# A change to a kernel

A Trainium2 kernel in raw Bass. Each change is traced through the code before it is run; then its result is given, and at the end why.

## The inputs

From the reference program:

~~~python
kernel_name = 'mk_xattn_ffn_d1_seqx_r4_c83f6c'
~~~

The reference program's inputs, by name, type and shape:

~~~text
x: float32 [8, 256, 256]
ctx_1024: float32 [8, 120, 256]
mask_BxS2_bf1: bool [8, 120]
L0_xattn_Wq: float32 [256, 256]
L0_xattn_bq: float32 [256]
L0_xattn_Wkv: float32 [256, 512]
L0_xattn_bkv: float32 [512]
L0_xattn_Wp: float32 [256, 256]
L0_xattn_bp: float32 [256]
L0_ffn_ln1_g: float32 [256]
L0_ffn_ln1_b: float32 [256]
L0_ffn_w1: float32 [1024, 256]
L0_ffn_b1: float32 [1024]
L0_ffn_ln2_g: float32 [1024]
L0_ffn_ln2_b: float32 [1024]
L0_ffn_w2: float32 [256, 1024]
L0_ffn_b2: float32 [256]
~~~

## The kernel

This version passes the check below. Parts that the changes do not touch are left out, as marked.

~~~python
from contextlib import ExitStack
import concourse.bass as bass
from concourse import mybir
ALU = mybir.AluOpType
ACT = mybir.ActivationFunctionType
F32 = mybir.dt.float32
BF16 = mybir.dt.bfloat16
F16 = mybir.dt.float16
I32 = mybir.dt.int32
U8 = mybir.dt.uint8
X = mybir.AxisListType.X
P = 128
LN_EPS = 1e-5
CLIP = 1e-5
ROUND = 1.5 * 2.0 ** 23
SHIFT = 1536.0
MASKED = 2.0 ** 126
RSQRT_MAGIC = 1597463007.0
def xattn_ffn(nc, x, ctxT, mask, maskT, Wq, bqT, Wkv, bkT, bv, Wp, bp, g1, b1n, w1T, b1, g2, b2n, w2T, b2, out):
    B, T, D = x.shape
    S = ctxT.shape[2]
    HID = w1T.shape[1]
    HD = 16
    H = D // HD
    NT = T // P
    NK = D // P
    NH = HID // P
    HPM = P // HD
    CH = 4
    NC = H // CH
    NG = H // 2
    HC = HID // 512
    PARTS = ((0, 0), (0, 1), (0, 2), (1, 0), (1, 1), (2, 0))
    R = len(PARTS)
    QK = R * HD
    VW = HD + 1
    ctx = ExitStack()
    with ctx:
        sb = lambda name, shape, dt=F32: ctx.enter_context(nc.sbuf_tensor(name, shape, dt))
        ps = lambda name: ctx.enter_context(nc.psum_tensor(name, [P, 512], F32))
        sem = lambda name: ctx.enter_context(nc.semaphore(name))
        wq = sb("wq", [P, NK, D])
        wkv = sb("wkv", [P, NK, 2 * D])
        wp = sb("wp", [P, NK, D])
        w1q = sb("w1q", [P, NK, HID], BF16)
        w2q = sb("w2q", [P, NH, D], BF16)
        wraw = sb("wraw", [P, 2, NK * HID])
        wtmp = sb("wtmp", [P, NK * HID])
        wsum = sb("wsum", [P, 2])
        wmean = sb("wmean", [P, 2])
        wscale = sb("wscale", [P, 2])
        wmean127 = sb("wmean127", [P, 2])
# ... lines 53 to 55 left out
        bv_row = sb("bv_row", [P, D])
        bp_row = sb("bp_row", [P, D])
        b2_row = sb("b2_row", [P, D])
        g1_row = sb("g1_row", [P, D])
        b1n_row = sb("b1n_row", [P, D])
        g2_row = sb("g2_row", [P, HID])
        b2n_row = sb("b2n_row", [P, HID])
        b1_f = sb("b1_f", [1, 2, HID])
        b1_part = sb("b1_part", [1, 3, HID], BF16)
        b1s = sb("b1s", [R, HID], BF16)
# ... lines 66 to 72 left out
        ones = sb("ones", [P, P])
        sel = sb("sel", [2 * H, H, S], BF16)
        x_raw = [sb(f"x_raw{p}", [P, NT, D]) for p in range(2)]
        xb = [sb(f"xb{p}", [P, NT, D]) for p in range(2)]
        cT = [sb(f"cT{p}", [P, NK, S]) for p in range(2)]
        xn = sb("xn", [P, NT, D])
# ... lines 79 to 86 left out
        kst = [sb(f"kst{p}", [QK + 1, H, S], BF16) for p in range(2)]
        q_spill = [nc.dram_tensor(f"q_spill{p}", [3, D, T], BF16, kind="Internal").ap() for p in range(2)]
        k_spill = [nc.dram_tensor(f"k_spill{p}", [3, D, S], BF16, kind="Internal").ap() for p in range(2)]
# ... lines 90 to 98 stand in the diff
        pT = sb("pT", [S, H, T])
        rden = sb("rden", [P, NT, H])
        o_sb = sb("o_sb", [P, NT, D])
        oT = sb("oT", [P, NT, NK, P])
        x1 = [sb(f"x1_{p}", [P, NT, D]) for p in range(2)]
# ... lines 104 to 112 stand in the diff
        deq1 = sb("deq1", [P, NT])
        inv1 = sb("inv1", [P, NT])
# ... lines 115 to 122 left out
        negmu = sb("negmu", [P, NT])
        usq = sb("usq", [P, NT])
        var3 = sb("var3", [P, NT])
        rs3 = sb("rs3", [P, NT])
        tmp3 = sb("tmp3", [P, NT])
        nb3 = sb("nb3", [P, NT])
# ... lines 129 to 135 left out
        sc = [ps("ps_sc0"), ps("ps_sc1")]
        pv = ps("pv")
        pg = [ps("pg0"), ps("pg1")]
        pa = ps("pa")
# ... lines 140 to 146 stand in the diff
        s_b1s = sem("s_b1s")
        s_const = sem("s_const")
        s_pset = sem("s_pset")
        s_vset = sem("s_vset")
        s_wabs = sem("s_wabs")
        s_wtot = sem("s_wtot")
# ... lines 153 to 159 stand in the diff
        s_xnT = sem("s_xnT")
        s_q_ps = sem("s_q_ps")
# ... lines 162 to 164 left out
        s_v = sem("s_v")
# ... lines 166 to 168 left out
        s_stok = sem("s_stok")
        s_max = sem("s_max")
        s_mch = sem("s_mch")
        s_mT_ps = sem("s_mT_ps")
        s_mT = sem("s_mT")
# ... lines 174 to 181 left out
        s_x1 = sem("s_x1")
# ... lines 183 to 187 left out
        s_q1b = sem("s_q1b")
        s_g1 = sem("s_g1")
        s_gelu = sem("s_gelu")
        s_mu = sem("s_mu")
# ... lines 192 to 200 left out
        s_deq = sem("s_deq")
        s_y = sem("s_y")
        s_out = sem("s_out")
        def wait(eng, s, value):
# ... lines 205 to 237 stand in the diff
            def load(b, p):
                wait(sp, s_xn, 1 * (b - 1))
                wait(sp, s_xb, 1 * (b - 1))
                sp.dma_start(x_raw[p][:, :, :], x[b].rearrange("(t p) d -> p t d", p=P)).then_inc(s_x[p], 16)
                wait(sp, s_kv_ps, 1 * (b - 1))
                sp.dma_start(cT[p][:, :, :], ctxT[b].rearrange("(k p) s -> p k s", p=P)).then_inc(s_c[p], 16)
            def stack(b, p):
                wait(sp, s_stack[p], NSTACK * 8 * (b - p))
                sp.wait_ge(s_split, 8 * b + 4)
# ... lines 247 to 259 left out
            def store(b):
                for t in range(NT):
                    sp.wait_ge(s_y, NT * b + t + 1)
                    sp.dma_start(out[b, t * P:(t + 1) * P, :], y[:, t, :]).then_inc(s_out, 16)
# ... lines 264 to 305 stand in the diff
            def build(ins, n):
                ins.then_inc(s_const, 1)
# ... lines 308 to 318 left out
            for half in range(2):
                build(nc.gpsimd.affine_select(out=sel[:, :, :], in_=sel[:, :, :], compare_op=ALU.not_equal, fill=1.0,
                                              base=-H * half, pattern=[[-1, H], [0, S]], channel_multiplier=1), 11 + half)
# ... lines 322 to 337 stand in the diff
                nc.gpsimd.tensor_tensor(xb[p][:, :, :], x_raw[p][:, :, :],
                                        bp_row[:, :].rearrange("p (o d) -> p o d", o=1).to_broadcast([P, NT, D]),
                                        ALU.add).then_inc(s_xb, 1)
            def split(b, p):
                wait(pool, s_spill[1 - p], 16 * (b + p))
                c = Chain(pool, s_split, 8, b)
                for s, n, f, rest, parts in ((s_qf, NK, q_f, q_rest, q_part), (s_kf, NK, k_f, k_rest, k_part)):
                    pool.wait_ge(s, n * (b + 1))
                    c.step(nc.gpsimd.tensor_scalar(parts[:, 0], f[:, :, :], 1.0, 0.0, ALU.mult, ALU.add))
                    c.step(nc.gpsimd.tensor_tensor(rest[:, :, :], f[:, :, :], parts[:, 0], ALU.subtract))
                    c.step(nc.gpsimd.tensor_scalar(parts[:, 1], rest[:, :, :], 1.0, 0.0, ALU.mult, ALU.add))
                    c.step(nc.gpsimd.tensor_tensor(parts[:, 2], rest[:, :, :], parts[:, 1], ALU.subtract))
                c.end()
            def scale_parts(b):
                pool.wait_ge(s_q1h, b + 1)
                wait(pool, s_q1T, NT * b)
                c = Chain(pool, s_scale1, 4, b)
                wide = lambda a, n: a.rearrange("p (t o) -> p t o", o=1).to_broadcast([P, NT, n])
                c.step(nc.gpsimd.tensor_scalar(s_part[:, :, 0:3], wide(inv1[:, :], 3), 1.0, 0.0, ALU.mult, ALU.add))
                c.step(nc.gpsimd.tensor_tensor(rest1[:, :], inv1[:, :], s_part[:, :, 0], ALU.subtract))
                c.step(nc.gpsimd.tensor_scalar(s_part[:, :, 3:5], wide(rest1[:, :], 2), 1.0, 0.0, ALU.mult, ALU.add))
# ... lines 359 to 364 stand in the diff
                                        b2_row[:, :].rearrange("p (o d) -> p o d", o=1).to_broadcast([P, NT, D]),
                                        ALU.add).then_inc(s_x1b, 1)
            def gain(b, t):
                pool.wait_ge(s_xh, NT * b + t + 1)
                wait(pool, s_q2h, NT * b)
                nc.gpsimd.tensor_tensor(hh[:, t, :], u[:, t, :], g2_row[:, :], ALU.mult).then_inc(s_gain, 1)
            def quantise(b, t):
                pool.wait_ge(s_hh, 5 * (NT * b + t + 1))
# ... lines 373 to 394 stand in the diff
                act.wait_ge(s_xnT_ps, b + 1)
                nc.scalar.activation(xnT[:, :, :].rearrange("p k t -> p (k t)"), pa[:, :], ACT.Copy).then_inc(s_xnT, 1)
            def queries(b):
                act.wait_ge(s_q_ps, b + 1)
                wait(act, s_split, 8 * b)
                for m in range(NK):
                    nc.scalar.activation(q_f[:, m, :], pa[:, m * T:(m + 1) * T], ACT.Identity,
                                         bias=bq_col[:, m:m + 1], scale=HD ** -0.5).then_inc(s_qf, 1)
            def keys(b):
                act.wait_ge(s_kv_ps, b + 1)
                wait(act, s_split, 8 * b)
                for m in range(NK):
                    nc.scalar.activation(k_f[:, m, :], pb[:, m * S:(m + 1) * S], ACT.Identity,
                                         bias=bk_col[:, m:m + 1]).then_inc(s_kf, 1)
# ... lines 409 to 425 left out
            def gelu(b, t):
                for c in range(HC):
                    act.wait_ge(s_g1, HC * (NT * b + t) + c + 1)
                    if c == 0:
                        wait(act, s_gain, NT * b)
                    nc.scalar.activation(u[:, t, c * 512:(c + 1) * 512], pg[c][:, :], ACT.Gelu,
                                         scale=deq1[:, t:t + 1], accum_out=usum[:, t, c:c + 1]).then_inc(s_gelu, 1)
            def squares(b, t):
                act.wait_ge(s_mu, NT * b + t + 1)
                wait(act, s_usq, NT * b + t)
                nc.scalar.activation(junk[:, :], u[:, t, :], ACT.Square, bias=negmu[:, t:t + 1],
                                     accum_out=usq[:, t:t + 1]).then_inc(s_usq, 1)
            def normalise_hidden(b, t):
# ... lines 439 to 446 stand in the diff
                    for t in range(NT):
# ... lines 448 to 469 stand in the diff
                pe.wait_ge(s_xn, b + 1)
                wait(pe, s_qf, NK * b)
                for t in range(NT):
                    for k in range(NK):
                        last = nc.tensor.transpose(pa[:, k * T + t * P:k * T + (t + 1) * P],
                                                   xn[:, t, k * P:(k + 1) * P], ident[:, :])
                last.then_inc(s_xnT_ps, 1)
            def queries(b):
                pe.wait_ge(s_xnT, b + 1)
                for m in range(NK):
                    for k in range(NK):
                        last = nc.tensor.matmul(pa[:, m * T:(m + 1) * T], wq[:, k, m * P:(m + 1) * P],
                                                xnT[:, k, :], start=(k == 0), stop=(k == NK - 1))
# ... lines 483 to 489 stand in the diff
                                                cT[p][:, k, :], start=(k == 0), stop=(k == NK - 1))
                for k in range(NK):
# ... lines 492 to 502 stand in the diff
                        pe.wait_ge(s_max, NC * NT * b + n - 1)
                    for j in range(CH):
                        last = nc.tensor.matmul(sc[n % 2][:, j * S:(j + 1) * S],
                                                qst[p][:, c * CH + j, t * P:(t + 1) * P], kst[p][:, c * CH + j, :],
                                                start=True, stop=True)
# ... lines 508 to 514 stand in the diff
                                        ident_bf[:, :]).then_inc(s_mT_ps, 1)
            def key_scores(b, p, g):
                if g == 0:
                    pe.wait_ge(s_mT, b + 1)
                if g < 2:
                    pe.wait_ge(s_max, NC * NT * (b + 1) - 1 + g)
                else:
                    pe.wait_ge(s_exp, NG * b + g - 1)
                for j in range(2):
                    h = 2 * g + j
                    dst = sc[g % 2][0:S, j * T:(j + 1) * T]
                    nc.tensor.matmul(dst, kst[p][0:QK, h, :], qst[p][0:QK, h, :], start=True, stop=False)
                    last = nc.tensor.matmul(dst, sel[:, h, :], mT[:, :], start=False, stop=True)
                last.then_inc(s_sT, 1)
            def values(b, p, t, g):
                pe.wait_ge(s_exp, NG * b + g + 1)
                if g == 0:
                    pe.wait_ge(s_v, b + 1)
                    wait(pe, s_o, NT * b + t)
                for h in (2 * g, 2 * g + 1):
                    last = nc.tensor.matmul(pv[:, h * VW:(h + 1) * VW], pT[:, h, t * P:(t + 1) * P], vaug[p][:, h, :],
                                            start=True, stop=True)
# ... lines 537 to 545 stand in the diff
                    last = nc.tensor.transpose(pb[:, k * P:(k + 1) * P], o_sb[:, t, k * P:(k + 1) * P], ident[:, :])
                last.then_inc(s_oT_ps, 1)
                pe.wait_ge(s_oT, NT * b + t + 1)
                for k in range(NK):
                    last = nc.tensor.matmul(pb[:, 256:256 + D], oT[:, t, k, :], wp[:, k, :],
# ... lines 551 to 556 stand in the diff
                    wait(pe, s_q2b, NT * b)
                else:
                    pe.wait_ge(s_q1b, 2 * (NT * b + t))
# ... lines 560 to 564 left out
                pe.wait_ge(s_q1b, 2 * (NT * b + t + 1))
                for c in range(HC):
                    cols = slice(c * 512, (c + 1) * 512)
                    if t == 0:
                        wait(pe, s_y, NT * b)
                    else:
                        pe.wait_ge(s_gelu, HC * (NT * b + t - 1) + c + 1)
                    for k in range(NK):
                        nc.tensor.matmul(pg[c][:, :], q1b[:, t, k, :], w1q[:, k, cols], start=(k == 0), stop=False)
# ... lines 574 to 581 stand in the diff
                    last = nc.tensor.transpose(pf[:, k * P // 2:(k + 1) * P // 2].bitcast(F16),
# ... lines 583 to 671 stand in the diff
                nc.vector.reciprocal(rden[:, t, :], acc[:, :, HD]).then_inc(s_rden, 1)
                dve.wait_ge(s_rden, NT * b + t + 1)
                nc.vector.tensor_tensor(o_sb[:, t, :].rearrange("p (h d) -> p h d", h=H), acc[:, :, 0:HD],
                                        rden[:, t, :].rearrange("p (h o) -> p h o", o=1).to_broadcast([P, H, HD]),
                                        ALU.mult).then_inc(s_o, 1)
            def first_residual(b, p, t):
                dve.wait_ge(s_wp, NT * b + t + 1)
# ... lines 679 to 696 stand in the diff
                c.step(nc.vector.tensor_reduce(amax1[:, :], h1[:, :, :], X, ALU.max, apply_absolute_value=True))
                c.step(nc.vector.tensor_scalar(amax1[:, :], amax1[:, :], CLIP, None, ALU.max))
                c.step(nc.vector.reciprocal(sc1[:, :], amax1[:, :]))
                c.step(nc.vector.tensor_scalar(sc1[:, :], sc1[:, :], 127.0, None, ALU.mult))
                wait(dve, s_gelu, HC * NT * b)
                c.step(nc.vector.tensor_scalar(deq1[:, :], amax1[:, :], wmean127[:, 0:1], None, ALU.mult))
                wait(dve, s_scale1, 4 * b)
                c.step(nc.vector.tensor_scalar(inv1[:, :], sc1[:, :], wscale[:, 0:1], None, ALU.mult))
                c.end()
                wait(dve, s_q1T, NT * b)
                for t in range(NT):
                    last = nc.vector.tensor_scalar(q1h[:, t, :], h1[:, t, :], sc1[:, t:t + 1], SHIFT,
                                                   ALU.mult, ALU.add)
                last.then_inc(s_q1h, 1)
            def hidden_stats(b):
                for t in range(NT):
                    dve.wait_ge(s_gelu, HC * (NT * b + t + 1))
                    nc.vector.tensor_scalar(negmu[:, t:t + 1], usum[:, t, 0:1], usum[:, t, 1:2], -1.0 / HID,
# ... lines 715 to 726 stand in the diff
                c = Chain(dve, s_hh, 5 * NT, b)
                c.k = 5 * t
                c.step(nc.vector.tensor_tensor(hh[:, t, :], hh[:, t, :], b2n_row[:, :], ALU.add))
                c.step(nc.vector.tensor_reduce(amax2[:, t:t + 1], hh[:, t, :], X, ALU.max, apply_absolute_value=True))
                c.step(nc.vector.tensor_scalar(amax2[:, t:t + 1], amax2[:, t:t + 1], CLIP, None, ALU.max))
                c.step(nc.vector.reciprocal(deq2[:, t:t + 1], amax2[:, t:t + 1]))
                wait(dve, s_q2h, NT * b)
                c.step(nc.vector.tensor_scalar(sc2[:, t:t + 1], deq2[:, t:t + 1], 127.0, None, ALU.mult))
            def second_T(b, t):
                dve.wait_ge(s_q2T, NT * b + t + 1)
                wait(dve, s_g2, NT * b)
                nc.vector.tensor_scalar(q2b[:, t].rearrange("p k t -> p (k t)"), pf[:, :].bitcast(F16), -SHIFT, None,
# ... lines 739 to 804 stand in the diff
    from concourse import mybir as _mybir
# ... lines 806 to 830 left out
~~~

## The check

Each version is built for the chip and then run in the instruction-level simulator with its race detector on. The run must end, and the outputs must be finite and agree with the reference within bounds. A version can fail by a data race, a semaphore race, a deadlock, NaN or inf, wrong values, a read of memory that it has not written, or a refusal by the build. The simulator fills memory that was never written with NaN and refuses most reads of bytes that still belong to an earlier tile. The race detector takes semaphore waits and drains, with what follows from them, as order. Queue order serves between TensorE's matmuls and transposes, except in the row-tile case below; on another engine it does not order a compute instruction's write after an earlier compute instruction's read, whatever the distance. It also counts as data races, when nothing orders them, two engines on one PSUM bank and 32-partition quadrant, reads included; two matmuls from different row tiles of one tiling mode into one bank and quadrant; and two Pool instructions in which different Q7 cores both read or both write the same 16 partitions, the cores being counted from each operand's start partition. A wait on an engine's compute instruction covers its earlier compute instructions. Most reads of SBUF or PSUM bytes last written under another tensor's name are refused, padding included.

## Change 1, to the kernel above

~~~diff
--- before.py
+++ after.py
@@ -90,9 +90,9 @@
         vaug = [sb(f"vaug{p}", [S, H, VW]) for p in range(2)]
         st1 = sb("st1", [P, NT, 6])
         mv1 = sb("mv1", [P, NT, 2])
-        var1 = sb("var1", [P, NT])
-        rs1 = sb("rs1", [P, NT])
-        tmp1 = sb("tmp1", [P, NT])
+        var12 = sb("var12", [P, 2 * NT])
+        rs12 = sb("rs12", [P, 2 * NT])
+        tmp12 = sb("tmp12", [P, 2 * NT])
         negm = sb("negm", [P, NT, H])
         m_part = sb("m_part", [P, NT, 2 * H], BF16)
         mT = sb("mT", [2 * H, T], BF16)
@@ -104,9 +104,6 @@
         x1b = sb("x1b", [P, NT, D])
         st2 = sb("st2", [P, NT, 6])
         mv2 = sb("mv2", [P, NT, 2])
-        var2 = sb("var2", [P, NT])
-        rs2 = sb("rs2", [P, NT])
-        tmp2 = sb("tmp2", [P, NT])
         h1 = sb("h1", [P, NT, D])
         amax1 = sb("amax1", [P, NT])
         sc1 = sb("sc1", [P, NT])
@@ -140,7 +137,9 @@
         pb = ps("pb")
         pf = ps("pf")
         s_wproj = sem("s_wproj")
-        s_rows = sem("s_rows")
+        s_attn_rows = sem("s_attn_rows")
+        s_ffn_rows = sem("s_ffn_rows")
+        s_wp_in = sem("s_wp_in")
         s_wraw = [sem("s_w1raw"), sem("s_w2raw")]
         s_mask = sem("s_mask")
         s_b1 = sem("s_b1")
@@ -153,7 +152,9 @@
         s_wqt = sem("s_wqt")
         s_x = [sem("s_x_p0"), sem("s_x_p1")]
         s_c = [sem("s_c_p0"), sem("s_c_p1")]
-        s_ln1 = sem("s_ln1")
+        s_st1 = sem("s_st1")
+        s_st2 = sem("s_st2")
+        s_rs = sem("s_rs")
         s_xn = sem("s_xn")
         s_xb = sem("s_xb")
         s_xnT_ps = sem("s_xnT_ps")
@@ -205,33 +206,36 @@
             if not isinstance(value, int) or value > 0:
                 eng.wait_ge(s, value)
         class Chain:
-            def __init__(self, eng, s, per, b):
-                self.eng, self.s, self.per, self.b, self.k = eng, s, per, b, 0
-            def step(self, ins):
+            def __init__(self, eng, s, per, b, k=0):
+                self.eng, self.s, self.per, self.b, self.k = eng, s, per, b, k
+            def done(self):
+                wait(self.eng, self.s, self.per * self.b + self.k)
+            def count(self, ins):
                 ins.then_inc(self.s, 1)
                 self.k += 1
-                self.eng.wait_ge(self.s, self.per * self.b + self.k)
+            def step(self, ins):
+                self.count(ins)
+                self.done()
             def end(self):
                 assert self.k == self.per, (self.k, self.per)
-        def rsqrt(c, v, yv, t):
-            c.step(nc.vector.tensor_scalar(t.bitcast(I32), v.bitcast(I32), 1, None, ALU.logical_shift_right))
-            c.step(nc.vector.tensor_scalar(yv.bitcast(I32), t.bitcast(I32), -1.0, RSQRT_MAGIC, ALU.mult, ALU.add))
-            for _ in range(3):
-                c.step(nc.vector.scalar_tensor_tensor(t, yv, -0.5, v, ALU.mult, ALU.mult))
-                c.step(nc.vector.tensor_tensor(t, t, yv, ALU.mult))
-                c.step(nc.vector.scalar_tensor_tensor(yv, t, 1.5, yv, ALU.add, ALU.mult))
+        def rsqrt_step(k, v, yv, t):
+            if k == 0:
+                return nc.vector.tensor_scalar(t.bitcast(I32), v.bitcast(I32), 1, None, ALU.logical_shift_right)
+            if k == 1:
+                return nc.vector.tensor_scalar(yv.bitcast(I32), t.bitcast(I32), -1.0, RSQRT_MAGIC, ALU.mult, ALU.add)
+            if k % 3 == 2:
+                return nc.vector.scalar_tensor_tensor(t, yv, -0.5, v, ALU.mult, ALU.mult)
+            if k % 3 == 0:
+                return nc.vector.tensor_tensor(t, t, yv, ALU.mult)
+            return nc.vector.scalar_tensor_tensor(yv, t, 1.5, yv, ALU.add, ALU.mult)
         RSQRT = 11
         LN3 = 1 + RSQRT + 1
-        FRONT = 5 + RSQRT + NT + 8
+        STATS = 2 * NT + 1
+        FRONT = NT + 8
         NSTACK = 1 + 2 * R
-        def steps(engine, prologue, step):
-            step(-1, 0, prep=True)
-            step(0, 1, prep=True, att=True)
-            for i in range(1, B - 1, 2):
-                step(i, 0, prep=True, att=True, feed=True)
-                step(i + 1, 1, prep=True, att=True, feed=True)
-            step(B - 1, 0, att=True, feed=True)
-            step(B, 1, feed=True)
+        def steps(step):
+            for i in range(-1, B + 2):
+                step(i, (i + 1) % 2, prep=i + 1 < B, att=0 <= i < B, expand=0 <= i - 1 < B, reduce=0 <= i - 2)
         block = ctx.enter_context(nc.Block())
         @block.sync
         def _(sp):
@@ -264,42 +268,36 @@
             load(0, 0)
             sp.dma_start(wq[:, :, :], Wq.rearrange("(k p) n -> p k n", p=P)).then_inc(s_wproj, 16)
             sp.dma_start(bq_raw[:, :], bqT).then_inc(s_wproj, 16)
+            sp.dma_start(wkv[:, :, :], Wkv.rearrange("(k p) n -> p k n", p=P)).then_inc(s_wproj, 16)
             sp.dma_start(bk_col[:, :], bkT).then_inc(s_wproj, 16)
-            sp.dma_start(wkv[:, :, :], Wkv.rearrange("(k p) n -> p k n", p=P)).then_inc(s_wproj, 16)
             sp.dma_start(mask_row_u8[:, :], mask.rearrange("b s -> (b s)").rearrange("(o n) -> o n", o=1)).then_inc(s_mask, 16)
             sp.dma_start(mask_col_u8[:, :], maskT).then_inc(s_mask, 16)
-            for row, src in ((bv_row, bv), (bp_row, bp), (b2_row, b2), (g1_row, g1), (b1n_row, b1n)):
-                sp.dma_start(row[:, :], src.rearrange("(o n) -> o n", o=1).to_broadcast([P, D])).then_inc(s_rows, 16)
-            for row, src in ((g2_row, g2), (b2n_row, b2n)):
-                sp.dma_start(row[:, :], src.rearrange("(o n) -> o n", o=1).to_broadcast([P, HID])).then_inc(s_rows, 16)
-            sp.dma_start(b1_f[:, 0, :], b1.rearrange("(o n) -> o n", o=1)).then_inc(s_b1, 16)
-            sp.dma_start(wraw[:, 0, :].rearrange("p (k n) -> p k n", k=NK),
-                         w1T.rearrange("(k p) n -> p k n", p=P)).then_inc(s_wraw[0], 16)
-            sp.dma_start(wraw[:, 1, :].rearrange("p (k n) -> p k n", k=NH),
-                         w2T.rearrange("(k p) n -> p k n", p=P)).then_inc(s_wraw[1], 16)
-            sp.dma_start(wp[:, :, :], Wp.rearrange("(k p) n -> p k n", p=P)).then_inc(s_rows, 16)
-            sp.wait_ge(s_pset, 5)
-            for r, (_, j) in enumerate(PARTS):
-                sp.dma_start(b1s[r:r + 1, :], b1_part[0:1, j, :]).then_inc(s_b1s, 16)
-            def step(i, p, prep=False, att=False, feed=False):
+            for row, src in ((bv_row, bv), (bp_row, bp)):
+                sp.dma_start(row[:, :], src.rearrange("(o n) -> o n", o=1).to_broadcast([P, D])).then_inc(s_attn_rows, 16)
+            load(1, 1)
+            def step(i, p, prep, att, expand, reduce):
+                if prep and i > -1 and i + 2 < B:
+                    load(i + 2, 1 - p)
                 if prep:
                     stack(i + 1, p)
-                if feed:
-                    store(i - 1)
-            load(1, 1)
-            step(-1, 0, prep=True)
-            load(2, 0)
-            step(0, 1, prep=True)
-            for i in range(1, B - 3, 2):
-                load(i + 2, 1)
-                step(i, 0, prep=True, feed=True)
-                load(i + 3, 0)
-                step(i + 1, 1, prep=True, feed=True)
-            load(B - 1, 1)
-            step(B - 3, 0, prep=True, feed=True)
-            step(B - 2, 1, prep=True, feed=True)
-            step(B - 1, 0, feed=True)
-            step(B, 1, feed=True)
+                if i == -1:
+                    feed_forward_weights()
+                if reduce:
+                    store(i - 2)
+            def feed_forward_weights():
+                sp.dma_start(wp[:, :, :], Wp.rearrange("(k p) n -> p k n", p=P)).then_inc(s_wp_in, 16)
+                sp.dma_start(wraw[:, 0, :].rearrange("p (k n) -> p k n", k=NK),
+                             w1T.rearrange("(k p) n -> p k n", p=P)).then_inc(s_wraw[0], 16)
+                sp.dma_start(wraw[:, 1, :].rearrange("p (k n) -> p k n", k=NH),
+                             w2T.rearrange("(k p) n -> p k n", p=P)).then_inc(s_wraw[1], 16)
+                sp.dma_start(b1_f[:, 0, :], b1.rearrange("(o n) -> o n", o=1)).then_inc(s_b1, 16)
+                for row, src in ((g1_row, g1), (b1n_row, b1n), (b2_row, b2), (g2_row, g2), (b2n_row, b2n)):
+                    n = row.shape[1]
+                    sp.dma_start(row[:, :], src.rearrange("(o n) -> o n", o=1).to_broadcast([P, n])).then_inc(s_ffn_rows, 16)
+                sp.wait_ge(s_pset, 5)
+                for r, (_, j) in enumerate(PARTS):
+                    sp.dma_start(b1s[r:r + 1, :], b1_part[0:1, j, :]).then_inc(s_b1s, 16)
+            steps(step)
             sp.wait_ge(s_out, 16 * B * NT)
         @block.gpsimd
         def _(pool):
@@ -322,16 +320,16 @@
             pool.wait_ge(s_mask, 32)
             build(nc.gpsimd.tensor_scalar(mask_row[:, :], mask_row_u8[:, :], MASKED, -MASKED, ALU.mult, ALU.add), 13)
             build(nc.gpsimd.tensor_scalar(mask_col[:, :], mask_col_u8[:, :], MASKED, -MASKED, ALU.mult, ALU.add), 14)
-            pool.wait_ge(s_b1, 16)
-            def part(k, ins):
-                ins.then_inc(s_pset, 1)
-                pool.wait_ge(s_pset, k)
-            part(1, nc.gpsimd.tensor_scalar(b1_part[:, 0, :], b1_f[:, 0, :], 1.0, 0.0, ALU.mult, ALU.add))
-            part(2, nc.gpsimd.tensor_tensor(b1_f[:, 1, :], b1_f[:, 0, :], b1_part[:, 0, :], ALU.subtract))
-            part(3, nc.gpsimd.tensor_scalar(b1_part[:, 1, :], b1_f[:, 1, :], 1.0, 0.0, ALU.mult, ALU.add))
-            part(4, nc.gpsimd.tensor_tensor(b1_f[:, 0, :], b1_f[:, 1, :], b1_part[:, 1, :], ALU.subtract))
-            part(5, nc.gpsimd.tensor_scalar(b1_part[:, 2, :], b1_f[:, 0, :], 1.0, 0.0, ALU.mult, ALU.add))
-            pool.wait_ge(s_rows, 16 * 8)
+            def b1_parts():
+                def part(k, ins):
+                    ins.then_inc(s_pset, 1)
+                    pool.wait_ge(s_pset, k)
+                pool.wait_ge(s_b1, 16)
+                part(1, nc.gpsimd.tensor_scalar(b1_part[:, 0, :], b1_f[:, 0, :], 1.0, 0.0, ALU.mult, ALU.add))
+                part(2, nc.gpsimd.tensor_tensor(b1_f[:, 1, :], b1_f[:, 0, :], b1_part[:, 0, :], ALU.subtract))
+                part(3, nc.gpsimd.tensor_scalar(b1_part[:, 1, :], b1_f[:, 1, :], 1.0, 0.0, ALU.mult, ALU.add))
+                part(4, nc.gpsimd.tensor_tensor(b1_f[:, 0, :], b1_f[:, 1, :], b1_part[:, 1, :], ALU.subtract))
+                part(5, nc.gpsimd.tensor_scalar(b1_part[:, 2, :], b1_f[:, 0, :], 1.0, 0.0, ALU.mult, ALU.add))
             def residual_input(b, p):
                 pool.wait_ge(s_x[p], 8 * (b + 2 - p))
                 wait(pool, s_x1, NT * (b - 1))
@@ -359,6 +357,7 @@
                 c.step(nc.gpsimd.tensor_tensor(s_part[:, :, 5], rest1[:, :], s_part[:, :, 3], ALU.subtract))
                 c.end()
             def second_residual(b, p):
+                pool.wait_ge(s_ffn_rows, 80)
                 pool.wait_ge(s_x1, NT * (b + 1))
                 wait(pool, s_y, NT * b)
                 nc.gpsimd.tensor_tensor(x1b[:, :, :], x1[p][:, :, :],
@@ -373,22 +372,25 @@
                 wait(pool, s_q2T, NT * b)
                 nc.gpsimd.tensor_scalar(q2h[:, t, :], hh[:, t, :], sc2[:, t:t + 1], SHIFT, ALU.mult, ALU.add
                                         ).then_inc(s_q2h, 1)
-            def step(i, p, prep=False, att=False, feed=False):
-                if feed:
-                    scale_parts(i - 1)
-                    second_residual(i - 1, p)
+            def step(i, p, prep, att, expand, reduce):
+                if reduce:
+                    quantise(i - 2, 0)
                 if prep:
                     residual_input(i + 1, p)
-                    if not feed:
-                        split(i + 1, p)
-                if feed:
+                if reduce:
+                    quantise(i - 2, 1)
+                if expand:
+                    scale_parts(i - 1)
+                if prep:
+                    split(i + 1, p)
+                if i == -1:
+                    b1_parts()
+                if expand:
+                    second_residual(i - 1, p)
                     gain(i - 1, 0)
                     gain(i - 1, 1)
-                    if prep:
-                        split(i + 1, p)
-                    quantise(i - 1, 0)
-                    quantise(i - 1, 1)
-            steps(pool, None, step)
+            pool.wait_ge(s_attn_rows, 32)
+            steps(step)
         @block.scalar
         def _(act):
             def normalised_T(b):
@@ -439,8 +441,12 @@
                 act.wait_ge(s_ln3, LN3 * (b + 1))
                 nc.scalar.activation(u[:, t, :], u[:, t, :], ACT.Identity, scale=rs3[:, t:t + 1],
                                      bias=nb3[:, t:t + 1]).then_inc(s_xh, 1)
-            def step(i, p, prep=False, att=False, feed=False):
-                if feed:
+            def step(i, p, prep, att, expand, reduce):
+                if prep:
+                    normalised_T(i + 1)
+                    queries(i + 1)
+                    keys(i + 1)
+                if expand:
                     for t in range(NT):
                         first_T(i - 1, t)
                         gelu(i - 1, t)
@@ -448,22 +454,18 @@
                         squares(i - 1, t)
                 if att:
                     maxima_T(i)
-                if prep:
-                    normalised_T(i + 1)
-                    queries(i + 1)
-                    keys(i + 1)
                 for g in range(NG):
                     if att:
                         exponentials(i, g)
-                    if feed and g in (1, 3):
-                        normalise_hidden(i - 1, (g - 1) // 2)
+                    if expand and g in (3, 5):
+                        normalise_hidden(i - 1, (g - 3) // 2)
                 if att:
                     for t in range(NT):
                         output_T(i, t)
             act.wait_ge(s_vset, 1)
             act.wait_ge(s_wproj, 64)
             act.wait_ge(s_const, 14)
-            steps(act, None, step)
+            steps(step)
         @block.tensor
         def _(pe):
             def transposes_x(b):
@@ -483,7 +485,7 @@
                 last.then_inc(s_q_ps, 1)
             def keys_values(b, p):
                 pe.wait_ge(s_c[p], 8 * (b + 2 - p))
-                wait(pe, s_mT, b)
+                wait(pe, s_x1, NT * (b - 1))
                 for m in range(NK):
                     for k in range(NK):
                         last = nc.tensor.matmul(pb[:, m * S:(m + 1) * S], wkv[:, k, m * P:(m + 1) * P],
@@ -492,11 +494,11 @@
                     last = nc.tensor.matmul(pb[0:S, 256:256 + D], cT[p][:, k, :], wkv[:, k, D:2 * D],
                                             start=(k == 0), stop=(k == NK - 1))
                 last.then_inc(s_kv_ps, 1)
-            def token_scores(b, p, t):
-                if t == 0:
+            def token_scores(b, p, first, until):
+                if first == 0:
                     pe.wait_ge(s_stack[p], NSTACK * 8 * (b + 2 - p))
-                for c in range(NC):
-                    n = NC * t + c
+                for n in range(first, until):
+                    t, c = divmod(n, NC)
                     if n < 2:
                         wait(pe, s_exp, NG * b - 1 + n)
                     else:
@@ -508,7 +510,7 @@
                     last.then_inc(s_stok, 1)
             def transposes_max(b):
                 wait(pe, s_x1, NT * b)
-                pe.wait_ge(s_v, b + 1)
+                pe.wait_ge(s_v, min(b + 2, B))
                 for t in range(NT):
                     pe.wait_ge(s_mch, 2 * (NT * b + t + 1))
                     nc.tensor.transpose(pb[0:2 * H, t * P // 2:(t + 1) * P // 2].bitcast(BF16), m_part[:, t, :],
@@ -537,9 +539,8 @@
                 if g == NG - 1:
                     last.then_inc(s_pv, 1)
             def project(b, t, prep):
+                pe.wait_ge(s_wp_in, 16)
                 pe.wait_ge(s_o, NT * b + t + 1)
-                if t == 0 and prep:
-                    pe.wait_ge(s_v, b + 2)
                 if t > 0:
                     pe.wait_ge(s_x1, NT * b + t)
                 for k in range(NK):
@@ -551,6 +552,8 @@
                                             start=(k == 0), stop=(k == NK - 1))
                 last.then_inc(s_wp, 1)
             def first_product(b, t):
+                pe.wait_ge(s_wqt, 1)
+                pe.wait_ge(s_b1s, 16 * R)
                 pe.wait_ge(s_q1h, b + 1)
                 pe.wait_ge(s_scale1, 4 * (b + 1))
                 if t == 0:
@@ -574,8 +577,9 @@
                     nc.tensor.matmul(pg[c][:, :], sTb[:, t, :], b1s[:, cols], start=False, stop=True).then_inc(s_g1, 1)
             def second_product(b, t):
                 pe.wait_ge(s_q2h, NT * b + t + 1)
+                pe.wait_ge(s_wqt, 2)
                 if t == 0:
-                    pe.wait_ge(s_q1b, 2 * NT * (b + 1))
+                    pe.wait_ge(s_q1b, 2 * NT * min(b + 2, B))
                 else:
                     pe.wait_ge(s_q2b, NT * b + t)
                 for k in range(NH):
@@ -583,89 +587,101 @@
                                                q2h[:, t, k * P:(k + 1) * P], ident_h[:, :])
                 last.then_inc(s_q2T, 1)
                 pe.wait_ge(s_q2b, NT * b + t + 1)
-                pe.wait_ge(s_gelu, HC * NT * (b + 1))
+                pe.wait_ge(s_gelu, HC * NT * min(b + 2, B))
                 for k in range(NH):
                     last = nc.tensor.matmul(pg[t][:, 0:D], q2b[:, t, k, :], w2q[:, k, :],
                                             start=(k == 0), stop=(k == NH - 1))
                 last.then_inc(s_g2, 1)
-            def step(i, p, prep=False, att=False, feed=False):
-                if feed:
-                    first = isinstance(i, int)
+            def weight_totals():
+                pe.wait_ge(s_wabs, 2)
+                nc.tensor.matmul(pf[:, 0:2], ones[:, :], wsum[:, :], start=True, stop=True).then_inc(s_wtot, 1)
+            def step(i, p, prep, att, expand, reduce):
                 if att:
-                    token_scores(i, 1 - p, 0)
-                if feed:
-                    first_product(i - 1, 0)
+                    token_scores(i, 1 - p, 0, 2)
+                if reduce:
+                    second_product(i - 2, 0)
                 if att:
-                    token_scores(i, 1 - p, 1)
-                if feed:
-                    first_product(i - 1, 1)
-                if att:
-                    transposes_max(i)
+                    token_scores(i, 1 - p, 2, 6)
                 if prep:
                     transposes_x(i + 1)
                     queries(i + 1)
                     keys_values(i + 1, p)
+                if reduce:
+                    second_product(i - 2, 1)
+                if expand:
+                    first_product(i - 1, 0)
+                    first_product(i - 1, 1)
                 if att:
+                    token_scores(i, 1 - p, 6, 8)
+                    transposes_max(i)
                     for g in range(NG):
                         key_scores(i, 1 - p, g)
                         if g >= 2:
                             values(i, 1 - p, 0, g - 2)
                     values(i, 1 - p, 0, NG - 2)
                     values(i, 1 - p, 0, NG - 1)
-                if feed:
-                    second_product(i - 1, 0)
-                if att:
                     for g in range(NG):
                         values(i, 1 - p, 1, g)
                     project(i, 0, prep)
-                if feed:
-                    second_product(i - 1, 1)
-                if att:
                     project(i, 1, prep)
+                if i == -1:
+                    weight_totals()
             pe.wait_ge(s_const, 12)
-            pe.wait_ge(s_wabs, 2)
-            nc.tensor.matmul(pf[:, 0:2], ones[:, :], wsum[:, :], start=True, stop=True).then_inc(s_wtot, 1)
             pe.wait_ge(s_wproj, 64)
-            pe.wait_ge(s_rows, 16 * 8)
-            pe.wait_ge(s_wqt, 2)
-            pe.wait_ge(s_b1s, 16 * R)
-            steps(pe, None, step)
+            steps(step)
         @block.vector
         def _(dve):
+            def statistics(b, src, st, mv, s, cols, mul, add):
+                c = Chain(dve, s, STATS, b)
+                for t in range(NT):
+                    c.count(nc.vector.bn_stats(st[:, t, :], src[:, t, :]))
+                for t in range(NT):
+                    wait(dve, s, STATS * b + t + 1)
+                    c.count(nc.vector.bn_aggr(mv[:, t, :], st[:, t, :]))
+                c.done()
+                c.count(nc.vector.tensor_scalar(var12[:, cols], mv[:, :, 1], mul, add, ALU.mult, ALU.add))
+                c.end()
+            def roots_and_maxima(i, prep, att, expand):
+                cols = slice(0 if prep else NT, 2 * NT if expand else NT)
+                c = Chain(dve, s_rs, RSQRT, i + 1)
+                if prep:
+                    dve.wait_ge(s_st1, STATS * (i + 2))
+                if expand:
+                    dve.wait_ge(s_st2, STATS * i)
+                for k in range(RSQRT):
+                    c.done()
+                    c.count(rsqrt_step(k, var12[:, cols], rs12[:, cols], tmp12[:, cols]))
+                    if att and k % 3 == 1:
+                        maximum(i, k // 3)
+                c.done()
             def normalise(b, p):
-                dve.wait_ge(s_x[p], 8 * (b + 2 - p))
                 wait(dve, s_xnT_ps, b)
-                c = Chain(dve, s_ln1, 5 + RSQRT, b)
                 for t in range(NT):
-                    c.step(nc.vector.bn_stats(st1[:, t, :], x_raw[p][:, t, :]))
-                for t in range(NT):
-                    c.step(nc.vector.bn_aggr(mv1[:, t, :], st1[:, t, :]))
-                c.step(nc.vector.tensor_scalar(var1[:, :], mv1[:, :, 1], LN_EPS, None, ALU.add))
-                rsqrt(c, var1[:, :], rs1[:, :], tmp1[:, :])
-                c.end()
-                for t in range(NT):
-                    last = nc.vector.tensor_scalar(xn[:, t, :], x_raw[p][:, t, :], mv1[:, t, 0:1], rs1[:, t:t + 1],
+                    last = nc.vector.tensor_scalar(xn[:, t, :], x_raw[p][:, t, :], mv1[:, t, 0:1], rs12[:, t:t + 1],
                                                    ALU.subtract, ALU.mult)
                 last.then_inc(s_xn, 1)
             def values_bias(b, p):
                 dve.wait_ge(s_kv_ps, b + 1)
                 dve.wait_ge(s_kf, NK * (b + 1))
                 wait(dve, s_pv, NT * (b - 1))
+                dve.wait_ge(s_attn_rows, 32)
                 nc.vector.tensor_tensor(vaug[p][:, :, 0:HD],
                                         pb[0:S, 256:256 + D].rearrange("s (h d) -> s h d", h=H),
                                         bv_row[0:S, :].rearrange("s (h d) -> s h d", h=H), ALU.add).then_inc(s_v, 1)
-            def maxima(b, t):
+            def maximum(b, n):
+                t, c = divmod(n, NC)
+                if c == 0:
+                    wait(dve, s_mch, 2 * (NT * b + t - 1))
+                dve.wait_ge(s_stok, NC * NT * b + n + 1)
+                nc.vector.tensor_reduce(negm[:, t, c * CH:(c + 1) * CH],
+                                        sc[c % 2][:, 0:CH * S].rearrange("p (h s) -> p h s", h=CH), X, ALU.max,
+                                        negate=True).then_inc(s_max, 1)
+            def split_maxima(b, t):
                 wait(dve, s_mT_ps, NT * b)
-                for c in range(NC):
-                    dve.wait_ge(s_stok, NC * (NT * b + t) + c + 1)
-                    nc.vector.tensor_reduce(negm[:, t, c * CH:(c + 1) * CH],
-                                            sc[c % 2][:, 0:CH * S].rearrange("p (h s) -> p h s", h=CH), X, ALU.max,
-                                            negate=True).then_inc(s_max, 1)
                 dve.wait_ge(s_max, NC * (NT * b + t + 1))
-                c = Chain(dve, s_mch, 2 * NT, b)
-                c.k = 2 * t
+                c = Chain(dve, s_mch, 2 * NT, b, 2 * t)
                 c.step(nc.vector.tensor_copy(m_part[:, t, 0:H], negm[:, t, :]))
-                c.step(nc.vector.tensor_tensor(m_part[:, t, H:2 * H], negm[:, t, :], m_part[:, t, 0:H], ALU.subtract))
+                c.count(nc.vector.tensor_tensor(m_part[:, t, H:2 * H], negm[:, t, :], m_part[:, t, 0:H], ALU.subtract))
             def attention_output(b, t):
                 dve.wait_ge(s_pv, NT * b + t + 1)
                 acc = pv[:, 0:H * VW].rearrange("p (h v) -> p h v", h=H)
@@ -679,18 +695,12 @@
                 dve.wait_ge(s_xb, b + 1)
                 nc.vector.tensor_tensor(x1[p][:, t, :], pb[:, 256:256 + D], xb[p][:, t, :], ALU.add).then_inc(s_x1, 1)
             def front(b, p):
-                dve.wait_ge(s_x1, NT * (b + 1))
                 c = Chain(dve, s_front, FRONT, b)
                 for t in range(NT):
-                    c.step(nc.vector.bn_stats(st2[:, t, :], x1[p][:, t, :]))
-                for t in range(NT):
-                    c.step(nc.vector.bn_aggr(mv2[:, t, :], st2[:, t, :]))
-                c.step(nc.vector.tensor_scalar(var2[:, :], mv2[:, :, 1], 1.0 + LN_EPS, LN_EPS * LN_EPS,
-                                               ALU.mult, ALU.add))
-                rsqrt(c, var2[:, :], rs2[:, :], tmp2[:, :])
-                for t in range(NT):
-                    c.step(nc.vector.tensor_scalar(h1[:, t, :], x1[p][:, t, :], mv2[:, t, 0:1], rs2[:, t:t + 1],
-                                                   ALU.subtract, ALU.mult))
+                    c.count(nc.vector.tensor_scalar(h1[:, t, :], x1[p][:, t, :], mv2[:, t, 0:1],
+                                                    rs12[:, NT + t:NT + t + 1], ALU.subtract, ALU.mult))
+                c.done()
+                dve.wait_ge(s_ffn_rows, 80)
                 row = lambda r: r[:, :].rearrange("p (o d) -> p o d", o=1).to_broadcast([P, NT, D])
                 c.step(nc.vector.tensor_tensor(h1[:, :, :], h1[:, :, :], row(g1_row), ALU.mult))
                 c.step(nc.vector.tensor_tensor(h1[:, :, :], h1[:, :, :], row(b1n_row), ALU.add))
@@ -715,12 +725,12 @@
                                             ALU.add, ALU.mult).then_inc(s_mu, 1)
             def hidden_scale(b):
                 dve.wait_ge(s_usq, NT * (b + 1))
-                dve.wait_ge(s_mu, NT * (b + 1))
                 wait(dve, s_xh, NT * b)
                 c = Chain(dve, s_ln3, LN3, b)
                 c.step(nc.vector.tensor_scalar(var3[:, :], usq[:, :], 1.0 / HID, LN_EPS, ALU.mult, ALU.add))
-                rsqrt(c, var3[:, :], rs3[:, :], tmp3[:, :])
-                c.step(nc.vector.tensor_tensor(nb3[:, :], negmu[:, :], rs3[:, :], ALU.mult))
+                for k in range(RSQRT):
+                    c.step(rsqrt_step(k, var3[:, :], rs3[:, :], tmp3[:, :]))
+                c.count(nc.vector.tensor_tensor(nb3[:, :], negmu[:, :], rs3[:, :], ALU.mult))
                 c.end()
             def hidden(b, t):
                 dve.wait_ge(s_gain, NT * b + t + 1)
@@ -739,66 +749,78 @@
                                         ALU.add).then_inc(s_q2b, 1)
             def second_residual(b, t):
                 nc.vector.tensor_scalar(amax2[:, t:t + 1], amax2[:, t:t + 1], wmean127[:, 1:2], None, ALU.mult
-                                        ).then_inc(s_deq2, 1)
-                dve.wait_ge(s_deq2, NT * b + t + 1)
+                                        ).then_inc(s_deq, 1)
+                dve.wait_ge(s_deq, NT * b + t + 1)
                 dve.wait_ge(s_g2, NT * b + t + 1)
                 dve.wait_ge(s_x1b, b + 1)
                 wait(dve, s_out, 16 * NT * b)
                 nc.vector.scalar_tensor_tensor(y[:, t, :], pg[t][:, 0:D], amax2[:, t:t + 1], x1b[:, t, :],
                                                ALU.mult, ALU.add).then_inc(s_y, 1)
-            def step(i, p, prep=False, att=False, feed=False):
-                if feed:
-                    front(i - 1, p)
-                if att:
-                    maxima(i, 0)
-                    maxima(i, 1)
-                if feed:
-                    hidden_stats(i - 1)
+            def step(i, p, prep, att, expand, reduce):
+                if reduce:
+                    hidden(i - 2, 0)
+                if prep:
+                    dve.wait_ge(s_x[p], 8 * (i + 1 + 2 - p))
+                    statistics(i + 1, x_raw[p], st1, mv1, s_st1, slice(0, NT), 1.0, LN_EPS)
+                if reduce:
+                    hidden(i - 2, 1)
+                if expand:
+                    dve.wait_ge(s_x1, NT * i)
+                    statistics(i - 1, x1[p], st2, mv2, s_st2, slice(NT, 2 * NT), 1.0 + LN_EPS, LN_EPS * LN_EPS)
+                if reduce:
+                    second_T(i - 2, 0)
+                if prep or expand:
+                    roots_and_maxima(i, prep, att, expand)
+                if att and not (prep or expand):
+                    for n in range(NC):
+                        maximum(i, n)
                 if prep:
                     normalise(i + 1, p)
-                if feed:
-                    hidden_scale(i - 1)
+                if expand:
+                    front(i - 1, p)
+                if reduce:
+                    second_T(i - 2, 1)
+                    second_residual(i - 2, 0)
+                    second_residual(i - 2, 1)
                 if prep:
                     values_bias(i + 1, p)
-                if feed:
-                    hidden(i - 1, 0)
+                if att:
+                    for n in range(NC, NC * NT):
+                        maximum(i, n)
+                    split_maxima(i, 0)
+                    split_maxima(i, 1)
+                if expand:
+                    hidden_stats(i - 1)
+                    hidden_scale(i - 1)
                 if att:
                     attention_output(i, 0)
-                if feed:
-                    second_T(i - 1, 0)
-                    hidden(i - 1, 1)
-                    second_residual(i - 1, 0)
-                if att:
                     attention_output(i, 1)
                     first_residual(i, 1 - p, 0)
-                if feed:
-                    second_T(i - 1, 1)
-                    second_residual(i - 1, 1)
-                if att:
                     first_residual(i, 1 - p, 1)
-            s_deq2 = s_deq
+                if i == -1:
+                    ternary_weights()
+            def ternary_weights():
+                for n in range(2):
+                    dve.wait_ge(s_wraw[n], 16)
+                    nc.vector.tensor_reduce(wsum[:, n:n + 1], wraw[:, n, :], X, ALU.add,
+                                            apply_absolute_value=True).then_inc(s_wabs, 1)
+                def link(k, ins):
+                    ins.then_inc(s_vset, 1)
+                    dve.wait_ge(s_vset, k)
+                dve.wait_ge(s_wtot, 1)
+                link(2, nc.vector.tensor_scalar(wmean[:, :], pf[:, 0:2], 1.0 / (D * HID), CLIP, ALU.mult, ALU.max))
+                link(3, nc.vector.reciprocal(wscale[:, :], wmean[:, :]))
+                link(4, nc.vector.tensor_scalar(wmean127[:, :], wmean[:, :], 1.0 / 127.0, None, ALU.mult))
+                for n, dst in ((0, w1q), (1, w2q)):
+                    link(5 + 2 * n, nc.vector.tensor_scalar(wtmp[:, :], wraw[:, n, :], wscale[:, n:n + 1], 1.0,
+                                                            ALU.mult, ALU.min))
+                    link(6 + 2 * n, nc.vector.tensor_scalar(wtmp[:, :], wtmp[:, :], -1.0, ROUND, ALU.max, ALU.add))
+                    nc.vector.tensor_scalar(dst[:, :, :].rearrange("p k n -> p (k n)"), wtmp[:, :], -ROUND, None,
+                                            ALU.add).then_inc(s_wqt, 1)
+                    dve.wait_ge(s_wqt, n + 1)
             dve.wait_ge(s_wproj, 64)
             nc.vector.tensor_scalar(bq_col[:, :], bq_raw[:, :], HD ** -0.5, None, ALU.mult).then_inc(s_vset, 1)
-            for n in range(2):
-                dve.wait_ge(s_wraw[n], 16)
-                nc.vector.tensor_reduce(wsum[:, n:n + 1], wraw[:, n, :], X, ALU.add,
-                                        apply_absolute_value=True).then_inc(s_wabs, 1)
-            def link(k, ins):
-                ins.then_inc(s_vset, 1)
-                dve.wait_ge(s_vset, k)
-            dve.wait_ge(s_wtot, 1)
-            link(2, nc.vector.tensor_scalar(wmean[:, :], pf[:, 0:2], 1.0 / (D * HID), CLIP, ALU.mult, ALU.max))
-            link(3, nc.vector.reciprocal(wscale[:, :], wmean[:, :]))
-            link(4, nc.vector.tensor_scalar(wmean127[:, :], wmean[:, :], 1.0 / 127.0, None, ALU.mult))
-            for n, dst in ((0, w1q), (1, w2q)):
-                link(5 + 2 * n, nc.vector.tensor_scalar(wtmp[:, :], wraw[:, n, :], wscale[:, n:n + 1], 1.0,
-                                                        ALU.mult, ALU.min))
-                link(6 + 2 * n, nc.vector.tensor_scalar(wtmp[:, :], wtmp[:, :], -1.0, ROUND, ALU.max, ALU.add))
-                nc.vector.tensor_scalar(dst[:, :, :].rearrange("p k n -> p (k n)"), wtmp[:, :], -ROUND, None,
-                                        ALU.add).then_inc(s_wqt, 1)
-                dve.wait_ge(s_wqt, n + 1)
-            dve.wait_ge(s_rows, 16 * 8)
-            steps(dve, None, step)
+            steps(step)
 def kernel(**inputs):
     import numpy as _np
     import concourse.bacc as _bacc
~~~

### Trace

1. Hunks in order.
 - Buffers: var1/rs1/tmp1 and var2/rs2/tmp2 merge into `var12`, `rs12`, `tmp12`, each [P, 2*NT].
 - Semaphores: `s_rows` splits into `s_attn_rows`, `s_ffn_rows`, `s_wp_in`. `s_ln1` becomes `s_st1`, `s_st2`, `s_rs`.
 - Helpers: `Chain` gains `k`, `done`, `count`. `rsqrt` becomes `rsqrt_step`. `steps` becomes one loop from -1 to B+1, with `prep`, `att`, `expand` (batch i-1) and `reduce` (batch i-2).
 - SP: loads are reordered, and feed-forward weights load at i = -1.
 - Pool: `b1_parts` moves to i = -1, and quantise moves to `reduce`.
 - ACT: prep comes first, and `normalise_hidden` sits at g = 3 and 5.
 - PE: `keys_values`, `transposes_max`, `project`, `first_product` and `second_product` waits change; the step order is new.
 - DVE: interleaved roots and maxima, `statistics`, later weight preparation, and `reduce` work for i-2.

2. Sizes. The code fixes HD = 16. NT = 2 follows from token tiles (`token_scores(i, 1 - p, 6, 8)` with n = NC*t + c gives NC*NT = 8). H = 16, so NC = 4 and NG = 8. HC = 2 from `pg[c]` having two banks. The old loops used B - 3, so B is at least 4.

3. Startup, i = -1. Does any reader run before the smaller load groups arrive? ACT, PE and DVE wait `s_wproj` 64: wq, bq_raw, wkv and bk_col give four times 16. `values_bias` waits `s_attn_rows` 32 for two rows. `front` on DVE and `second_residual` on Pool wait `s_ffn_rows` 80 for five rows, and `gain` and `hidden` follow those on the same engines. `project` waits `s_wp_in` 16. All counts agree.

4. Does the weight preparation cycle at i = -1? SP issues `stack(0, 0)`, then the weights, then waits `s_pset` 5. Pool runs `split(0)` and then `b1_parts`, which waits `s_b1` 16, issued before that SP wait. PE's `weight_totals` waits `s_wabs` 2 from DVE, and DVE waits `s_wtot` 1 afterwards. No cycle is visible. The DVE read of `pf[:, 0:2]` precedes `s_wqt`, which `first_product` waits before it can use pf.

5. `roots_and_maxima` counts. k runs 0 to 10, and k % 3 == 1 holds at 1, 4, 7, 10, so n = 0, 1, 2, 3. `s_rs` grows by 11 at every step with prep or expand, i = -1 to B, without a gap; `RSQRT*(i+1)` fits. At k = 0 `done()` waits for the previous step's total. Column slices are 0:NT for prep alone, NT:2*NT for expand alone, and the whole for both. At i = -1 only the first half is read, which `statistics` wrote.

6. Can `rs12` be rewritten while `normalise` still reads it? The `xn` writes are not waited directly. Later in that step `values_bias` waits `s_kv_ps`, which PE raises after its `s_xn` wait. That closes it. `front` calls `c.done()` after its reads.

7. `negm` reuse: `wait(dve, s_mch, 2 * (NT * b + t - 1))`. For b = 1, t = 0 this is 2, the count after the split of (0, 0). For t = 1 it is 4, after (0, 1). Enough, although the second split instruction is only counted.

8. `negmu` reuse after the uncounted-for `nb3` wait: `hidden_stats(b+1)` waits `s_gelu` of b+1, and ACT reached that after `normalise_hidden(b)` waited `LN3*(b+1)`. Ordered through ACT.

9. PE order at a middle step: `token_scores 0..1`, `second_product(i-2, 0)`, `token_scores 2..5`, `transposes_x`, `queries`, `keys_values`, `second_product(i-2, 1)`, and only then `first_product(i-1, 0)` and `(i-1, 1)`. The new waits in `second_product` name `min(b + 2, B)`. Which batch does that include?

10. First reduce trip, i = 2, b = 0, t = 0. The line `pe.wait_ge(s_gelu, HC * NT * min(b + 2, B))` asks for 2*2*2 = 8. `s_gelu` rises once per (t, c): batch 0 gives 4, at i = 1. The other four come from `gelu(1, t)`. That function waits `s_g1`, `HC * (NT * b + t) + c + 1` = 5 for its first chunk.

11. `s_g1` is incremented only by the last matmul in `first_product`, `.then_inc(s_g1, 1)`, so batch 0 leaves 4. Count 5 needs `first_product(1, 0)`. PE issues that in the same step i = 2, after both calls of `second_product(0, t)`. Could it have been issued earlier? At i = 1 expand calls `first_product(0, ...)` only, since the argument is i - 1. So PE stands at a wait that only its own later instruction can satisfy.

12. The earlier wait in the same call, `pe.wait_ge(s_q1b, 2 * NT * min(b + 2, B))`, asks for 8 as well. `first_product` waits `2 * (NT * b + t + 1)`, so batch 0 accounts for 4. The producer body of `first_T` is left out, but its batch 1 input transposes belong with `first_product(1)`; the `s_gelu` line suffices without that.

13. Does another path rescue it? `first_product(1, 0)` itself waits `s_y`, NT * 1 = 2, for `t == 0`. `s_y` for batch 0 comes from DVE after `s_g2`, which is raised by `second_product(0)`. The two functions thus require each other: batch 1's gelu before batch 0's second product, and batch 0's y before batch 1's first product. No order of the calls would escape that cycle.

14. Remaining places, briefly. `transposes_max` waits `s_v` `min(b + 2, B)`; at step i, `keys_values(i+1)` is earlier on PE and `values_bias(i+1)` earlier on DVE than maxima 4 to 7, so it can be met. `keys_values` waits `s_x1` NT*(b-1), which frees pb from the prior projection. Pool `quantise(i-2, 0)` needs `hidden(i-2, 0)`, first on DVE.

15. Weighing. Steps 3 to 8 show no earlier race or unset read. The cycle in steps 10 to 13 depends on no timing: at i = 2 PE can never receive `s_gelu` 8. With B at least 4, `min(0 + 2, B)` is 2. The forecast is a deadlock at the first reduce step.

Verdict before the run: it deadlocks (chance of passing: 2 in 100).

### Result

The version deadlocked.

~~~text
DeadlockException: Deadlock detected!
simulate(): machine quiescent with 23 timeline(s) still parked — deadlock:
  Core 0: PE waits for ACT, ACT waits for PE.
  Core 0: PE is stuck at I-1605 (Matmult, kernel.py:586): s_q1b (Sem155) is 4 and must be >= 8. ACT I-835 (Activation, kernel.py
~~~

## Trying a fix

Steps 10 to 12 found it; PE stops at the earlier wait of step 12, `s_q1b` at 4 against 8. The message is cut inside PE's line, where it names ACT's instruction. Both `min(b + 2, B)` waits of `second_product` must ask only for batch b, the last earlier user of `pf` and `pg`.

~~~diff
--- before.py
+++ after.py
@@ -580,5 +580,5 @@
                 pe.wait_ge(s_wqt, 2)
                 if t == 0:
-                    pe.wait_ge(s_q1b, 2 * NT * min(b + 2, B))
+                    pe.wait_ge(s_q1b, 2 * NT * (b + 1))
                 else:
                     pe.wait_ge(s_q2b, NT * b + t)
@@ -588,5 +588,5 @@
                 last.then_inc(s_q2T, 1)
                 pe.wait_ge(s_q2b, NT * b + t + 1)
-                pe.wait_ge(s_gelu, HC * NT * min(b + 2, B))
+                pe.wait_ge(s_gelu, HC * NT * (b + 1))
                 for k in range(NH):
                     last = nc.tensor.matmul(pg[t][:, 0:D], q2b[:, t, k, :], w2q[:, k, :],
~~~

At i = 2 both waits become 4, reached at i = 1. Batch 1 then enters `pf` and `pg` only after `s_q2b` and `s_y` reach 2, so the banks stay ordered. The `s_v` minimum in `transposes_max` can be met and stays. The remaining risk is a reuse of `pf` or `s_part` in left-out lines, or a second fault in steps that never ran; a pass is likely. Chance of passing: 83 in 100.

The patched version passed the check.

The pass confirms that batch b's own counts suffice for both waits; the patched version was not run on a chip. The patch cures the fault and adds no order. It gives up none of the four-stage pipeline and takes back only two wait targets. The run did not test the two lines apart, so the `s_gelu` line rests on steps 10 and 11. The `s_v` minimum in `transposes_max` passed as it stood.

## Why change 1 failed

The rule comes from the code: an engine's instruction stream cannot pass a wait that only its own later instruction can satisfy, directly or through another engine. Before the change both waits asked for batch b alone, and PE's `step` issued both `first_product(i - 1, t)` calls before `second_product(i - 1, 0)`. A chip would hang too; the Trainium skill's hang-debugging page lists unsatisfiable semaphore waits as a cause.

The trace in hindsight. The forecast was right. Steps 9 to 12 decided it: the order in PE's `step` together with `min(b + 2, B)`. The trace followed the `s_gelu` wait, while PE stopped earlier at the `s_q1b` wait that step 12 names.

Step 13 holds: its two waits, `wait(pe, s_y, NT * b)` and the one on `s_gelu`, require each other, so moving the calls would not have cured it.

Step 12's link from `first_T` to PE rested on a left-out body; the message says that PE and ACT wait for each other, but it is cut before it names ACT's wait. By the printed order, with B at least 4, ACT stops earlier: `normalised_T(3)` waits for `s_xnT_ps` 4, which PE raises in `transposes_x(3)`, behind `second_product(0, 0)`. The trace did not follow that wait.

The pass of the patched version agrees with the counts and orders of steps 3 to 8 and 14.

To carry over. When a software pipeline is deepened and wait targets are raised to a later batch, check for each such wait that nothing which the added increments need, on any engine, is issued behind the wait or itself waits for work behind it.
